# FFN tail-chunk low half moved from Pool to the Vector engine under one counter, Pool's expert loop folded, and the first layer norm's statistics spread over the first attention units

A Trainium2 kernel in raw Bass, reviewed for correctness before it was run.

## The reference

~~~python
import numpy as np
import jax
import jax.numpy as jnp
def _softmax(x, axis=-1):
    return jax.nn.softmax(x, axis=axis)
def _gelu(x):
    return jax.nn.gelu(x, approximate=True)
def _silu(x):
    return jax.nn.silu(x)
def _sigmoid(x):
    return jax.nn.sigmoid(x)
def _layernorm(x, axis=-1, eps=1e-05):
    m = jnp.mean(x, axis=axis, keepdims=True)
    v = jnp.var(x, axis=axis, keepdims=True)
    return (x - m) / jnp.sqrt(v + eps)
def _scatter_add(tgt, idx, src, axis=0):
    return tgt.at[idx].add(src)
def _segment_sum(src, seg, n):
    return jax.ops.segment_sum(src, seg, n)
kernel_name = 'mk_xattn_ffn_d1_seqx_r8_dfa3d9'
def setup_inputs(seed: int=0):
    np.random.seed(seed)
    _w = jnp.asarray
    def _rec_inputs():
        import jax
        import jax.numpy as jnp
        _rk = jax.random.key(seed)
        x = -0.0002928 + 1 * jax.random.normal(jax.random.fold_in(_rk, 1), (8, 256, 128), jnp.float32)
        _lenS = 256 - jax.random.randint(jax.random.fold_in(_rk, 7), (8,), 0, max(1, 256 // 4) + 1, jnp.int32)
        _lenS2 = 256 - jax.random.randint(jax.random.fold_in(_rk, 8), (8,), 0, max(1, 256 // 4) + 1, jnp.int32)
        _ctx_1024P = jax.random.normal(jax.random.fold_in(_rk, 11), (8, 16, 128), jnp.float32)
        _ctx_1024c = jax.random.dirichlet(jax.random.fold_in(_rk, 511), 0.3 * jnp.ones((16,), jnp.float32), (8, 256))
        _ctx_1024t = jnp.einsum('bsk,bkd->bsd', _ctx_1024c, _ctx_1024P)
        _ctx_1024t = _ctx_1024t * jax.lax.rsqrt(jnp.mean(jnp.square(_ctx_1024t)) + 1e-12) * 0.953939
        ctx_1024 = -1.39393e-06 + 0.999914 * (_ctx_1024t + 0.3 * jax.random.normal(jax.random.fold_in(_rk, 611), (8, 256, 128), jnp.float32))
        _validS = jnp.arange(256)[None, :] < _lenS[:, None]
        _validS2 = jnp.arange(256)[None, :] < _lenS2[:, None]
        _causal = jnp.tril(jnp.ones((256, 256), dtype=bool))
        mask_BxSxS2_ik0 = jnp.where(jnp.broadcast_to(_validS2[:, None, :], (8, 256, 256)), 0, 1).astype(jnp.int32)
        return (x, ctx_1024, mask_BxSxS2_ik0)
    x, ctx_1024, mask_BxSxS2_ik0 = _rec_inputs()
    def _L0_xattn_setup():
        import jax, jax.numpy as jnp
        import numpy as np
        B, S, D, H = (2, 256, 128, 16)
        DK = D // H
        def _proj(x, w, b):
            y = jnp.einsum('bsd,ed->bse', x, w) + b
            return y.reshape(x.shape[0], -1, H, DK).transpose(0, 2, 1, 3)
        key = jax.random.key(seed)
        ks = jax.random.split(key, 12)
        scale = 1.0 / np.sqrt(D)
        inp = {'query': jax.random.normal(ks[0], (B, S, D), dtype=jnp.float32), 'key': jax.random.normal(ks[1], (B, S, D), dtype=jnp.float32), 'value': jax.random.normal(ks[2], (B, S, D), dtype=jnp.float32), 'mask': jnp.broadcast_to(jnp.tril(jnp.ones((S, S), dtype=jnp.int32)), (B, S, S)), 'wq': jax.random.normal(ks[3], (D, D), dtype=jnp.float32) * scale, 'bq': jnp.zeros((D,), dtype=jnp.float32), 'wk': jax.random.normal(ks[4], (D, D), dtype=jnp.float32) * scale, 'bk': jnp.zeros((D,), dtype=jnp.float32), 'wv': jax.random.normal(ks[5], (D, D), dtype=jnp.float32) * scale, 'bv': jnp.zeros((D,), dtype=jnp.float32), 'wo': jax.random.normal(ks[6], (D, D), dtype=jnp.float32) * scale, 'bo': jnp.zeros((D,), dtype=jnp.float32)}
        return inp
    _L0_xattn_all = _L0_xattn_setup()
    _L0_xattn_in = {k: v for k, v in _L0_xattn_all.items() if k in ('wq', 'bq', 'wk', 'bk', 'wv', 'bv', 'wo', 'bo')}
    del _L0_xattn_all
    def _L0_ffn_setup():
        import jax, jax.numpy as jnp
        import numpy as np
        B, T, C, E, H = (2, 256, 128, 4, 2730)
        key = jax.random.key(seed)
        ks = jax.random.split(key, 5)
        s = 0.02
        return {'x': jax.random.normal(ks[0], (B, T, C), dtype=jnp.float32), 'gate_w': jax.random.normal(ks[1], (E, C, H), dtype=jnp.float32) * s, 'gate_b': jnp.zeros((E, H), dtype=jnp.float32), 'up_w': jax.random.normal(ks[2], (E, C, H), dtype=jnp.float32) * s, 'up_b': jnp.zeros((E, H), dtype=jnp.float32), 'down_w': jax.random.normal(ks[3], (E, H, C), dtype=jnp.float32) * s, 'down_b': jnp.zeros((E, C), dtype=jnp.float32), 'router_w': jax.random.normal(ks[4], (C, E), dtype=jnp.float32) * s}
    _L0_ffn_all = _L0_ffn_setup()
    _L0_ffn_in = {k: v for k, v in _L0_ffn_all.items() if k in ('gate_w', 'gate_b', 'up_w', 'up_b', 'down_w', 'down_b', 'router_w')}
    del _L0_ffn_all
    return {'x': x, 'ctx_1024': ctx_1024, 'mask_BxSxS2_ik0': mask_BxSxS2_ik0, 'L0_xattn_wq': _L0_xattn_in['wq'], 'L0_xattn_bq': _L0_xattn_in['bq'], 'L0_xattn_wk': _L0_xattn_in['wk'], 'L0_xattn_bk': _L0_xattn_in['bk'], 'L0_xattn_wv': _L0_xattn_in['wv'], 'L0_xattn_bv': _L0_xattn_in['bv'], 'L0_xattn_wo': _L0_xattn_in['wo'], 'L0_xattn_bo': _L0_xattn_in['bo'], 'L0_ffn_gate_w': _L0_ffn_in['gate_w'], 'L0_ffn_gate_b': _L0_ffn_in['gate_b'], 'L0_ffn_up_w': _L0_ffn_in['up_w'], 'L0_ffn_up_b': _L0_ffn_in['up_b'], 'L0_ffn_down_w': _L0_ffn_in['down_w'], 'L0_ffn_down_b': _L0_ffn_in['down_b'], 'L0_ffn_router_w': _L0_ffn_in['router_w']}
def reference(x, ctx_1024, mask_BxSxS2_ik0, L0_xattn_wq, L0_xattn_bq, L0_xattn_wk, L0_xattn_bk, L0_xattn_wv, L0_xattn_bv, L0_xattn_wo, L0_xattn_bo, L0_ffn_gate_w, L0_ffn_gate_b, L0_ffn_up_w, L0_ffn_up_b, L0_ffn_down_w, L0_ffn_down_b, L0_ffn_router_w):
    import jax
    import jax.numpy as jnp
    def _L0_xattn_ref(query, key, value, mask, wq, bq, wk, bk, wv, bv, wo, bo):
        import jax, jax.numpy as jnp
        import numpy as np
        B, S, D, H = (2, 256, 128, 16)
        DK = D // H
        def _proj(x, w, b):
            y = jnp.einsum('bsd,ed->bse', x, w) + b
            return y.reshape(x.shape[0], -1, H, DK).transpose(0, 2, 1, 3)
        q = _proj(query, wq, bq)
        k = _proj(key, wk, bk)
        v = _proj(value, wv, bv)
        scores = jnp.einsum('bhqd,bhkd->bhqk', q, k) / jnp.sqrt(jnp.float32(DK))
        scores = jnp.where(mask[:, None, :, :] == 0, -jnp.inf, scores)
        p_attn = jax.nn.softmax(scores, axis=-1)
        x = jnp.einsum('bhqk,bhkd->bhqd', p_attn, v)
        x = x.transpose(0, 2, 1, 3).reshape(query.shape[0], -1, H * DK)
        return jnp.einsum('bsd,ed->bse', x, wo) + bo
    def _L0_ffn_ref(x, gate_w, gate_b, up_w, up_b, down_w, down_b, router_w):
        import jax, jax.numpy as jnp
        import numpy as np
        B, T, C, E, H = (2, 256, 128, 4, 2730)
        logits = jnp.einsum('btc,ce->bte', x, router_w)
        topk_vals, topk_idx = jax.lax.top_k(logits, 2)
        topk_weights = jax.nn.softmax(topk_vals, axis=-1)
        weights = jnp.sum(jax.nn.one_hot(topk_idx, E, dtype=x.dtype) * topk_weights[..., None], axis=-2)
        gate = jax.nn.silu(jnp.einsum('btc,ech->beth', x, gate_w) + gate_b[None, :, None, :])
        up = jnp.einsum('btc,ech->beth', x, up_w) + up_b[None, :, None, :]
        hidden = gate * up
        expert_out = jnp.einsum('beth,ehc->betc', hidden, down_w) + down_b[None, :, None, :]
        mixed = jnp.einsum('betc,bte->btc', expert_out, weights)
        return mixed
    x = x + _L0_xattn_ref(_layernorm(x, axis=-1), ctx_1024, ctx_1024, mask_BxSxS2_ik0, L0_xattn_wq, L0_xattn_bq, L0_xattn_wk, L0_xattn_bk, L0_xattn_wv, L0_xattn_bv, L0_xattn_wo, L0_xattn_bo)
    x = x + _L0_ffn_ref(_layernorm(x, axis=-1), L0_ffn_gate_w, L0_ffn_gate_b, L0_ffn_up_w, L0_ffn_up_b, L0_ffn_down_w, L0_ffn_down_b, L0_ffn_router_w)
    return x
_drawn_inputs = setup_inputs
def setup_inputs(seed=0):
    import zlib
    import numpy as np
    out = dict(_drawn_inputs(seed))
    spreads = {'L0_xattn_bq': (0.0, 0.287),
     'L0_xattn_bk': (0.0, 0.8),
     'L0_xattn_bv': (0.0, 0.1),
     'L0_xattn_bo': (0.0, 0.1),
     'L0_ffn_gate_b': (0.0, 0.8),
     'L0_ffn_up_b': (0.0, 0.8),
     'L0_ffn_down_b': (0.0, 0.1)}
    factors = {'L0_ffn_gate_w': 3.101, 'L0_ffn_up_w': 3.084, 'L0_ffn_down_w': 2.833}
    for name, (base, spread) in spreads.items():
        noise = np.random.default_rng([zlib.crc32(name.encode()), seed]).standard_normal(out[name].shape)
        drawn = base * np.exp(spread * noise) if base else spread * noise
        out[name] = jnp.asarray(drawn.astype(out[name].dtype))
    for name, factor in factors.items():
        out[name] = (out[name] * factor).astype(out[name].dtype)
    return out
~~~

## The kernel before

This version passed the check below.

Parts that the change does not touch are left out, as marked.

~~~python
from contextlib import ExitStack
import math
import concourse.bass as bass
from concourse import mybir
from concourse.alu_op_type import AluOpType as ALU
ACT = mybir.ActivationFunctionType
AX = mybir.AxisListType
F32, F32R, BF16, I32 = mybir.dt.float32, mybir.dt.float32r, mybir.dt.bfloat16, mybir.dt.int32
P = 128
B, S, D = 8, 256, 128
HEADS, DK = 16, 8
QT = S // P
G = 4
HG = HEADS // G
UNITS = QT * G
TOK = B * S
TILES = TOK // P
E, H = 4, 2730
FULL = H // P
TAIL = H - FULL * P
CH = FULL + 1
WRING = 3
TN = 512
TT = TOK // TN
GT = TN // P
STEPS = CH * TT
LAG = 2
UP0 = 64
SCALE = float(DK) ** -0.5
NEG = -3e38
LEAST = -3e38
EPS = 1e-5
C_ID, C_LOQ, C_LOK, C_HEAD, C_GE, C_GT, C_N = 0, P, P + 1, P + 2, P + 6, P + 22, P + 38
TASKS = [("TX", 1, 0), ("QK0", 2, 0), ("QK1", 3, 0), ("OVT1", 3, 2), ("QK2", 4, 2), ("OT", 5, 2), ("WO", 6, 0), ("QK3", 6, 2), ("V", 7, 0), ("OVT0", 7, 2)]
FRONT = ["TX", "QK0", "QK1", "QK2", "QK3", "V"]
POOL_LESS = G // 2
BACK = ["OVT1", "OT", "WO"]
EARLY = 3
TOP_LOGITS, TOP_WEIGHTS = 11, 16
LAST_TASKS = [("X1T0", 0, 0), ("X1T1", 1, 0), ("X1T2", 2, 0), ("XT0", 3, 0), ("OVT1", 3, 2), ("XT1", 4, 2),
              ("OT", 5, 2), ("WO", 6, 0), ("XT2", 6, 2), ("OVT0", 7, 2)]
FRONT_TASKS = ["TX", "QK0", "QK1", "V", "QK2", "QK3"]
def tasks_of(first, last):
    return LAST_TASKS if last else [t for t in TASKS if not (first and t[0] in BACK)]
def tasks_before(b, first):
    return 0 if first else len(TASKS) * b + len(tasks_of(True, False)) - len(TASKS)
def need(engine, sem, value):
    if not isinstance(value, int) or value > 0:
        engine.wait_ge(sem, value)
def program(nc, x, ctxT, mask, wts, bqk, bv, bo, consts, wfull, wtail, dbT, router, wscratch, out):
    ctx = ExitStack()
    with ctx:
        def sb(name, shape, dt=F32):
            return ctx.enter_context(nc.sbuf_tensor(name, shape, dt))
        def sem(name):
            return ctx.enter_context(nc.semaphore(name))
# ... lines 57 to 125 left out
        bank = [ctx.enter_context(nc.psum_tensor(f"bank{n}", [P, TN], F32)) for n in range(8)]
# ... lines 127 to 149 left out
        s_rsplit, s_centred = sem("router_split"), sem("xn2_centred")
        s_stat2, s_aggr2, s_var2 = sem("stats2_made"), sem("stats2_aggregated"), sem("variance2_made")
        s_rstd2, s_xn2 = sem("rstd2_made"), sem("xn2_made")
        s_xt, s_x1t = sem("last_xn2_transposed"), sem("last_x1_transposed")
        s_xhi, s_xlo = sem("xhi_made"), sem("last_xlo_made")
        s_rt, s_top2, s_rexp = sem("routed"), sem("router_vector_step"), sem("router_exp")
        s_wT, s_wTc, s_wst, s_mixb = sem("mixw_transposed"), sem("mixwT_copied"), sem("mixw_stored"), sem("mixb_loaded")
        s_raw = [sem(f"wraw_loaded{r}") for r in range(WRING)]
        s_rawt = sem("wtail_loaded")
        s_wh, s_w = sem("weights_high_made"), sem("weights_split")
        s_gate, s_up, s_down = sem("gate_done"), sem("up_done"), sem("down_done")
        s_tlo = sem("tail_hidden_low")
        s_silu, s_h, s_hhi, s_hlo = sem("silu_done"), sem("hidden_made"), sem("hidden_high"), sem("hidden_low")
        s_mix, s_add, s_addlast, s_out = sem("expert_mixed"), sem("acc_updated"), sem("last_acc_updated"), sem("out_stored")
        block = ctx.enter_context(nc.Block())
        def grouped(engine):
            def high_rows(g):
                return engine.tensor_tensor(qkhi[g % 2][:, :, :], qkf[g % 2][:, :, :],
                                            cst[:, C_LOQ:C_LOQ + 2].unsqueeze(2).to_broadcast([P, 2, S]), ALU.mult)
            def packed(slot, g):
                return engine.tensor_tensor(qkpack[slot][:, g, :, :], qkf[g % 2][:, :, :],
                                            qkhi[g % 2][:, :, :].bitcast(F32), ALU.subtract)
            def by_head(slot, g):
                return engine.tensor_tensor(qhead[slot][:, g, :, :],
                                            qkpack[slot][:, g, 0, :].bitcast(F32).unsqueeze(1).to_broadcast([P, HG, S]),
                                            cst[:, C_HEAD:C_HEAD + HG].unsqueeze(2).to_broadcast([P, HG, S]), ALU.mult)
            return high_rows, packed, by_head
        def batches(engine, core):
            core(0, 0, 0, True, False)
            with engine.Fori(0, (B - 2) // 2) as i:
                core(2 * i + 1, 1, i, False, False)
                core(2 * i + 2, 0, i + 1, False, False)
            core(B - 1, 1, (B - 1) // 2, False, True)
        def experts(engine, expert):
            expert(0, True)
            with engine.Fori(1, E) as e:
                expert(e, False)
        @block.sync
        def _(sp):
# ... lines 189 to 194 left out
            sp.dma_start(bqk_sb[:, :, :], bqk).then_inc(s_bqk, 16)
            sp.dma_start(x1[:, 2 * QT:TILES, :], by_tile[:, 2 * QT:TILES, :]).then_inc(s_x, 16)
            sp.dma_start(mask_sb[0][:, :, :], mask[0:S, :].rearrange("(t p) k -> p t k", p=P)).then_inc(s_mask[0], 16)
            sp.dma_start(bv_sb[:, :], bv.partition_broadcast(P)).then_inc(s_bvo, 16)
# ... lines 199 to 209 left out
            with sp.Fori(0, (B - 2) // 2) as i:
                load_batch(2 * i + 2, 0)
                load_batch(2 * i + 3, 1)
            def load_chunk(e, c, r, before):
                need(sp, s_w, before)
                sp.dma_start(wraw[r][:, :], wfull[bass.ds((e * FULL + c) * P, P), :]).then_inc(s_raw[r], 16)
            def load_tail(e):
                need(sp, s_w, CH * e)
                sp.dma_start(wtraw[:, :], wtail[bass.ds(e * P, P), :]).then_inc(s_rawt, 16)
            def load_triple(e, c, head, first):
                for r in range(WRING):
                    if head:
# ... lines 222 to 246 left out
        def _(pool):
            pool.memset(expo[:, :], -0.5).then_inc(s_psetup, 1)
            pool.memset(vaug[0][:, :, :, :], 0.0).then_inc(s_psetup, 1)
            pool.wait_ge(s_psetup, 2)
            pool.memset(vaug[0][:, :, :, DK:DK + 1], 1.0).then_inc(s_psetup, 1)
            def reciprocal_deviations(t0, t1, count):
                pool.wait_ge(s_var, count)
                pool.tensor_tensor(rstd[:, t0:t1], mv[:, t0:t1, 1], expo[:, t0:t1], ALU.pow).then_inc(s_rstd, 1)
            reciprocal_deviations(0, QT, 1)
            reciprocal_deviations(QT, 2 * QT, 2)
# ... lines 257 to 276 left out
            for r in range(2):
                pool.memset(htail[r][:, :].bitcast(F32), 0.0).then_inc(s_psetup, 1)
            def qheads(b, slot, second):
                names, base = [t[0] for t in tasks_of(second, False)], tasks_before(b - 1, second)
                for g in range(G):
# ... lines 282 to 289 left out
                add_bias(b)
            qheads(1, 1, True)
            with pool.Fori(0, (B - 2) // 2) as i:
                qheads(2 * i + 2, 0, False)
                qheads(2 * i + 3, 1, False)
            pool.wait_ge(s_var2, 1)
            pool.tensor_tensor(rstd[:, 0:EARLY * GT], mv[:, 0:EARLY * GT, 1], expo[:, 0:EARLY * GT], ALU.pow).then_inc(s_rstd2, 1)
            pool.wait_ge(s_rstd2, 1)
            for k in range(EARLY):
                tiles = slice(GT * k, GT * (k + 1))
                pool.tensor_tensor(xn2[:, tiles, :], x1[:, tiles, :], mv[:, tiles, 0:1].to_broadcast([P, GT, P]),
                                   ALU.subtract).then_inc(s_centred, 1)
                pool.wait_ge(s_centred, k + 1)
                pool.tensor_tensor(xn2[:, tiles, :], xn2[:, tiles, :], rstd[:, tiles].unsqueeze(2).to_broadcast([P, GT, P]),
                                   ALU.mult).then_inc(s_xn2, 1)
            def split(raw, hi, lo, bias, count):
                w = hi.shape[-1]
                pool.tensor_tensor(hi[:, :], raw[:, 0:w], one[:, :].to_broadcast([P, w]), ALU.mult).then_inc(s_wh, 1)
                pool.tensor_copy(bias[:, :], raw[:, w:w + 2])
                pool.wait_ge(s_wh, count)
                pool.tensor_tensor(lo[:, :], raw[:, 0:w], hi[:, :].bitcast(F32), ALU.subtract).then_inc(s_w, 1)
            def add_shares(e, tiles=TT):
                for t in range(tiles):
                    pool.wait_ge(s_mix, TT * e + t + 1)
                    pool.tensor_tensor(acc[:, t, :], acc[:, t, :], mixed[t][:, :], ALU.add).then_inc(s_add, 1)
            def head_chunk(e, r, first):
                pool.wait_ge(s_raw[r], 16 * (FULL // WRING * e + 1))
                if not first:
                    pool.wait_ge(s_down, STEPS * (e - 1) + TT * (FULL - WRING + r) + TT)
                split(wraw[r], whi[r], wlo[r], wbias[r], CH * e + r + 1)
            def expert(e, first, last):
                for r in range(1, WRING):
                    head_chunk(e, r, first)
                if first:
                    pool.wait_ge(s_var2, 2)
                    pool.tensor_tensor(rstd[:, EARLY * GT:TILES], mv[:, EARLY * GT:TILES, 1], expo[:, EARLY * GT:TILES],
                                       ALU.pow).then_inc(s_rstd2, 1)
                    pool.wait_ge(s_top2, TOP_LOGITS)
                    pool.tensor_tensor(second[:, :], euler[:, :], share[:, :], ALU.pow).then_inc(s_rexp, 1)
                else:
                    add_shares(e - 1)
                with pool.Fori(1, FULL // WRING) as i:
                    for r in range(WRING):
                        pool.wait_ge(s_raw[r], 16 * (FULL // WRING * e + i + 1))
                        pool.wait_ge(s_down, STEPS * e + TT * (WRING * i + r - WRING) + TT)
                        split(wraw[r], whi[r], wlo[r], wbias[r], CH * e + WRING * i + r + 1)
                pool.wait_ge(s_rawt, 16 * (e + 1))
                need(pool, s_down, STEPS * e)
                split(wtraw, wthi, wtlo, wtbias, CH * e + CH)
                if not last:
                    head_chunk(e + 1, 0, False)
                for t in range(TT):
                    if t == 0:
                        pool.wait_ge(s_w, CH * e + CH + (0 if last else 1))
                    else:
                        pool.wait_ge(s_tlo, TT * e + t)
                    pool.wait_ge(s_hhi, STEPS * e + TT * FULL + t + 1)
                    pool.tensor_tensor(htail[t % 2][UP0:UP0 + TAIL, :], hid[t % 2][0:TAIL, :],
                                       htail[t % 2][0:TAIL, :].bitcast(F32), ALU.subtract).then_inc(s_tlo, 1)
                pool.wait_ge(s_tlo, TT * e + TT)
            head_chunk(0, 0, True)
            expert(0, True, False)
            with pool.Fori(1, E - 1) as e:
                expert(e, False, False)
            expert(E - 1, False, True)
            add_shares(E - 1, TT // 2)
        @block.scalar
        def _(act):
            def read_task(name, b, first, last, count, fb, fslot, bb):
                if name == "TX":
                    act.wait_ge(s_task, count)
                    act.activation(xnT[:, :], misc[:, 0:S], ACT.Copy).then_inc(s_read, 1)
                elif name[:2] == "QK":
                    g = int(name[2])
                    act.wait_ge(s_task, count)
                    act.wait_ge(s_pack, G * fb + g - 1 - POOL_LESS)
                    for n in range(2):
                        ins = act.activation(qkf[g % 2][:, n, :], misc[:, n * S:(n + 1) * S], ACT.Identity,
                                             bias=bqk_sb[:, n, g:g + 1])
                    ins.then_inc(s_read, 1)
                elif name[:3] == "X1T":
# ... lines 371 to 391 left out
            def copy_ov(count, transposed):
                act.wait_ge(s_pv, count)
                need(act, s_task, transposed)
                act.activation(ov[:, :, :], ovb[:, :], ACT.Copy).then_inc(s_ov, 1)
            def core(b, slot, k, first, last):
                order = tasks_of(first, last)
                base = tasks_before(b, first)
# ... lines 399 to 441 left out
            def finish(n):
# ... lines 443 to 447 left out
                elif n == 3:
                    act.wait_ge(s_xt, 1)
                    act.activation(xhi[TT - 1], bank[5][:, :], ACT.Copy).then_inc(s_xhi, 1)
            def high(c, t, step):
                act.wait_ge(s_h, step + 1)
                need(act, s_down, step - 1)
                if c == FULL:
                    act.activation(htail[t % 2][0:TAIL, :], hid[t % 2][0:TAIL, :], ACT.Copy).then_inc(s_hhi, 1)
                else:
                    act.activation(hhi[t % 2][:, :], hid[t % 2][:, :], ACT.Copy).then_inc(s_hhi, 1)
            def step(c, bias, t, number, first, before):
                rows = TAIL if c == FULL else P
                act.wait_ge(s_gate, number + 1)
                act.activation(gact[t % 2][0:rows, :], bank[t % 2][0:rows, :], ACT.Silu,
                               bias=bias[0:rows, 0:1]).then_inc(s_silu, 1)
                if not first:
                    high(before, (t - 1) % TT, number - 1)
            def expert(e, head):
                def chunk(c, c_is, bias, first_chunk):
                    for t in range(TT):
                        if head and first_chunk:
# ... lines 469 to 480 left out
        def _(dve):
            def statistics(tiles):
                for t in tiles:
                    ins = dve.bn_stats(stat[:, t, :], x1[:, t, :])
                ins.then_inc(s_stat, 1)
            def variances(t0, t1, count):
                dve.wait_ge(s_stat, count - 1)
                for t in range(t0, t1):
                    ins = dve.bn_aggr(mv[:, t, :], stat[:, t, :])
                ins.then_inc(s_stat, 1)
                dve.wait_ge(s_stat, count)
                dve.tensor_scalar(mv[:, t0:t1, 1], mv[:, t0:t1, 1], EPS, None, ALU.add).then_inc(s_var, 1)
            def normalise(b):
                dve.wait_ge(s_rstd, b + 1 if isinstance(b, int) and b < 2 else 3)
                for qt in range(QT):
                    t = QT * b + qt
# ... lines 497 to 508 left out
            def read_task(name, count, fb, fslot, bb):
# ... lines 510 to 523 left out
                elif name[:2] == "XT":
                    k = int(name[2])
                    dve.wait_ge(s_xhi, k + 1)
                    dve.tensor_tensor(xlo[k], misc[:, :], xhi[k].bitcast(F32), ALU.subtract).then_inc(s_read, 1)
                elif name == "WO":
                    dve.wait_ge(s_task, count)
# ... lines 530 to 537 left out
            def variances2(t0, t1, batches_made):
# ... lines 539 to 542 left out
                dve.wait_ge(s_aggr2, 1 if t0 == 0 else 2)
                dve.tensor_scalar(mv[:, t0:t1, 1], mv[:, t0:t1, 1], EPS, None, ALU.add).then_inc(s_var2, 1)
            def core(b, slot, k, first, last):
                order = tasks_of(first, last)
# ... lines 547 to 551 left out
                for u in range(UNITS):
                    n = UNITS * b + u
                    qt = u // G
                    if u == 0 and not last:
                        normalise(b + 1)
                    dve.wait_ge(s_sc, n + 1)
                    need(dve, s_exp, n - 1)
                    if u == 0:
                        dve.wait_ge(s_mb, b + 1)
# ... lines 561 to 567 left out
                    run(u, 0)
                    dve.wait_ge(s_top, n + 1)
                    dve.tensor_scalar(negtop[u % 4][:, :], top[u % 4][:, :], 2.0, -SCALE / 2,
                                      ALU.mult, ALU.mult).then_inc(s_nt, 1)
                    if u == 0 and not first:
                        read_task("OVT0", base, 0, 0, b - 2)
                    if not (first and u < 2):
                        half0(n - 2, u % 2)
                    run(u, 1)
                    if first and u == 2:
                        variances(2 * QT, TILES, 6)
                    if last and u == 0:
                        variances2(0, EARLY * GT, B - QT)
                    if last and u == 1:
                        dve.wait_ge(s_ffnc, 32)
                        dve.tensor_copy(rsplit[:, 0, :], rw[:, :]).then_inc(s_rsplit, 1)
                        dve.wait_ge(s_rsplit, 1)
                        dve.tensor_tensor(rsplit[:, 1, :], rw[:, :], rsplit[:, 0, :].bitcast(F32), ALU.subtract).then_inc(s_rsplit, 1)
                    if u == 4 and not last:
                        bias_mask(b + 1, 1 - slot, k if slot == 0 else k + 1)
                    run(u, 2)
            def half0(m, parity):
                dve.wait_ge(s_pt, 2 * m + 1)
                need(dve, s_pv, m - 1)
                dve.tensor_copy(probT[parity][:, 0:2, :, :], ptb[0][:, :]).then_inc(s_pt0, 1)
            dve.wait_ge(s_x0, 16)
            statistics(range(QT))
            variances(0, QT, 2)
            dve.wait_ge(s_xsecond, 16)
            statistics(range(QT, 2 * QT))
            variances(QT, 2 * QT, 4)
            normalise(0)
            dve.wait_ge(s_x, 16)
            statistics(range(2 * QT, TILES))
            bias_mask(0, 0, 0)
            dve.wait_ge(s_cst, 16)
            high_rows, packed, by_head = grouped(dve)
            for n, g in enumerate((0, 2)):
                dve.wait_ge(s_front_read, g + 1)
                high_rows(g).then_inc(s_qkhi0, 1)
                dve.wait_ge(s_qkhi0, n + 1)
                packed(0, g).then_inc(s_pack0, 1)
                dve.wait_ge(s_pack0, n + 1)
# ... lines 611 to 621 left out
            def finish(n):
# ... lines 623 to 627 left out
                elif n == 2:
                    dve.wait_ge(s_rstd2, 2)
                    for t in range(EARLY * GT, TILES):
                        ins = dve.tensor_scalar(xn2[:, t, :], x1[:, t, :], mv[:, t, 0:1], rstd[:, t:t + 1],
                                                ALU.subtract, ALU.mult)
                    ins.then_inc(s_xn2, 1)
                elif n == 3:
                    dve.wait_ge(s_xhi, TT)
                    dve.tensor_tensor(xlo[TT - 1], bank[5][:, :], xhi[TT - 1].bitcast(F32), ALU.subtract).then_inc(s_xlo, 1)
                    dve.wait_ge(s_psetup, 8)
                    dve.wait_ge(s_ffnc, 32)
# ... lines 639 to 642 left out
            def top_two(n):
                if n == 4:
                    dve.wait_ge(s_rt, 1)
                    logits = bank[6][:, 0:TILES * 2 * E].rearrange("p (t h e) -> p t e h", h=2, e=E)
                    dve.tensor_reduce(lg[:, :, :], logits, AX.X, ALU.add).then_inc(s_top2, 1)
                elif n == 5:
                    dve.wait_ge(s_top2, 1)
                    dve.tensor_tensor(cge[:, :, :, :], other, own, ALU.is_ge).then_inc(s_top2, 1)
                    dve.tensor_tensor(cgt[:, :, :, :], other, own, ALU.is_gt).then_inc(s_top2, 1)
                elif n == 6:
                    dve.wait_ge(s_top2, 3)
                    dve.tensor_reduce(ltop[:, :], lg[:, :, :], AX.X, ALU.max).then_inc(s_top2, 1)
                    dve.tensor_tensor(cge[:, :, :, :], cge[:, :, :, :], before, ALU.mult).then_inc(s_top2, 1)
                    dve.tensor_tensor(cgt[:, :, :, :], cgt[:, :, :, :], after, ALU.mult).then_inc(s_top2, 1)
                elif n == 7:
                    dve.wait_ge(s_top2, 6)
                    dve.tensor_tensor(cge[:, :, :, :], cge[:, :, :, :], cgt[:, :, :, :], ALU.add).then_inc(s_top2, 1)
                    dve.wait_ge(s_top2, 7)
                    dve.tensor_reduce(rank[:, :, :], cge[:, :, :, :], AX.X, ALU.add).then_inc(s_top2, 1)
                elif n == 8:
                    dve.wait_ge(s_top2, 8)
                    dve.scalar_tensor_tensor(out=lg[:, :, :], in0=rank[:, :, :], scalar=1.5, in1=lg[:, :, :],
                                             op0=ALU.is_lt, op1=ALU.mult).then_inc(s_top2, 1)
                    dve.wait_ge(s_top2, 9)
                    dve.tensor_reduce(wsum[:, :], lg[:, :, :], AX.X, ALU.add).then_inc(s_top2, 1)
                    dve.wait_ge(s_top2, 10)
                    dve.scalar_tensor_tensor(out=share[:, :], in0=ltop[:, :], scalar=-2.0, in1=wsum[:, :],
                                             op0=ALU.mult, op1=ALU.add).then_inc(s_top2, 1)
                elif n == 10:
                    dve.wait_ge(s_rexp, 1)
                    dve.scalar_tensor_tensor(out=wexp[:, :, :], in0=rank[:, :, :], scalar=0.5,
                                             in1=second[:, :].unsqueeze(2).to_broadcast([P, TILES, E]),
                                             op0=ALU.is_lt, op1=ALU.max).then_inc(s_top2, 1)
                    dve.tensor_scalar(wsum[:, :], second[:, :], 1.0, None, ALU.add).then_inc(s_top2, 1)
                    dve.wait_ge(s_top2, 13)
                    dve.reciprocal(share[:, :], wsum[:, :]).then_inc(s_top2, 1)
                    dve.scalar_tensor_tensor(out=rank[:, :, :], in0=rank[:, :, :], scalar=1.5, in1=wexp[:, :, :],
                                             op0=ALU.is_lt, op1=ALU.mult).then_inc(s_top2, 1)
                    dve.wait_ge(s_top2, 15)
                    dve.tensor_tensor(mixw[:, :, :].rearrange("p e t -> p t e"), rank[:, :, :],
                                      share[:, :].unsqueeze(2).to_broadcast([P, TILES, E]), ALU.mult).then_inc(s_top2, 1)
                elif n == 11:
                    dve.wait_ge(s_wT, 1)
                    dve.tensor_copy(mixwT[:, :], bank[3][0:E * TILES, 0:P]).then_inc(s_wTc, 1)
            def low(t, step):
                dve.wait_ge(s_hhi, step + 1)
                dve.tensor_tensor(hlo[t % 2][:, :], hid[t % 2][:, :], hhi[t % 2][:, :].bitcast(F32),
                                  ALU.subtract).then_inc(s_hlo, 1)
            def mix(e, t):
                dve.wait_ge(s_down, STEPS * e + TT * FULL + t + 1)
                if t == 0:
                    dve.wait_ge(s_mixb, 16)
                dve.wait_ge(s_add, TT * e + t + 1)
                dve.scalar_tensor_tensor(out=mixed[t][:, :], in0=bank[4 + t][:, :], scalar=db_sb[:, bass.ds(e, 1)],
                                         in1=mixb[:, bass.ds(e * TOK + t * TN, TN)], op0=ALU.add,
                                         op1=ALU.mult).then_inc(s_mix, 1)
            def step(e, c_is, bias, t, number, ups, first_chunk, first, before):
                if first_chunk and t < 2:
                    if not first:
                        dve.wait_ge(s_tlo, TT * e - TT + t + 3)
                elif c_is == FULL and t >= 2:
                    dve.wait_ge(s_tlo, TT * e + t - 1)
                else:
                    need(dve, s_hlo, ups - 2)
                dve.wait_ge(s_silu, number + 1)
                if c_is == FULL:
                    dve.scalar_tensor_tensor(out=hid[t % 2][0:TAIL, :], in0=bank[t % 2][UP0:UP0 + TAIL, :],
                                             scalar=bias[UP0:UP0 + TAIL, 1:2],
                                             in1=gact[t % 2][0:TAIL, :], op0=ALU.add, op1=ALU.mult).then_inc(s_h, 1)
                else:
                    dve.wait_ge(s_up, ups)
                    dve.scalar_tensor_tensor(out=hid[t % 2][:, :], in0=bank[2 + t % 2][:, :],
                                             scalar=bias[:, 1:2], in1=gact[t % 2][:, :],
                                             op0=ALU.add, op1=ALU.mult).then_inc(s_h, 1)
                if before != FULL:
                    low((t - 1) % TT, number - 1)
            def expert(e, head):
                def chunk(c, c_is, bias, first_chunk):
                    for t in range(TT):
                        if head and c_is == 0 and isinstance(c, int):
                            finish(TT * c + t)
                            top_two(TT * c + t)
                        step(e, c_is, bias, t, STEPS * e + TT * c + t, (STEPS - TT) * e + TT * c + t + 1, first_chunk, head,
                             FULL if first_chunk and t == 0 else (c_is if t else 0))
                        if first_chunk and not head:
                            mix(e - 1, t)
                for r in range(WRING):
                    chunk(r, 0, wbias[r], r == 0)
                with dve.Fori(1, FULL // WRING) as i:
                    for r in range(WRING):
                        chunk(WRING * i + r, 0, wbias[r], False)
                chunk(FULL, FULL, wtbias, False)
            experts(dve, expert)
            for t in range(TT):
                mix(E - 1, t)
                if t >= TT // 2:
                    dve.wait_ge(s_mix, TT * (E - 1) + t + 1)
                    dve.tensor_tensor(acc[:, t, :], acc[:, t, :], mixed[t][:, :], ALU.add).then_inc(s_addlast, 1)
        @block.tensor
        def _(pe):
            def run_task(name, count, fb, fslot, fk, bb, bslot):
                need(pe, s_read, count - 1)
                if name == "TX":
                    pe.wait_ge(s_xn, fb + 1)
# ... lines 747 to 749 left out
                elif name[:2] == "QK":
                    g = int(name[2])
                    pe.wait_ge(s_ctx[fslot], 16 * (fk + 1))
                    for n, moving in ((0, xnT), (1, ctx_sb[fslot])):
                        ins = pe.matmul(misc[:, n * S:(n + 1) * S], wqk[:, n, g, :, :].rearrange("p q c -> p (q c)"), moving[:, :], start=True, stop=True)
                    ins.then_inc(s_task, 1)
                elif name == "V":
                    for kt in range(QT):
                        ins = pe.matmul(misc[:, kt * P:(kt + 1) * P], ctx_sb[fslot][:, kt * P:(kt + 1) * P], w4[:, 2, :],
                                        start=True, stop=True)
                    ins.then_inc(s_task, 1)
                elif name[:3] == "OVT":
# ... lines 762 to 807 left out
            def weigh_values(m, slot, u, tiles):
# ... lines 809 to 817 left out
                ins.then_inc(s_pv, 1)
            def core(b, slot, k, first, last):
                order = tasks_of(first, last)
                base = tasks_before(b, first)
# ... lines 822 to 882 left out
            def finish(n, up):
# ... lines 884 to 889 left out
                elif (n, up) == (2, 0):
                    pe.wait_ge(s_rsplit, 2)
                    route(range(EARLY * GT // 2))
                elif (n, up) == (2, 1):
                    pe.wait_ge(s_read, base + 3)
                    last_transposes(misc, x1).then_inc(s_x1t, 1)
                elif (n, up) == (3, 0):
                    route(range(EARLY * GT // 2, EARLY * GT * 3 // 4))
                    pe.wait_ge(s_xn2, TT)
                    last_transposes(bank[5], xn2).then_inc(s_xt, 1)
                    route(range(EARLY * GT * 3 // 4, EARLY * GT))
                    pe.wait_ge(s_xlo, 1)
                    route(range(EARLY * GT, TILES)).then_inc(s_rt, 1)
                elif (n, up) == (4, 1):
                    pe.wait_ge(s_top2, 1)
                elif (n, up) == (5, 0):
                    pe.wait_ge(s_add, TT)
                elif (n, up) == (11, 0):
                    pe.wait_ge(s_top2, TOP_WEIGHTS)
                    pe.wait_ge(s_h, 10)
                    pe.transpose(bank[3][0:E * TILES, 0:P], mixw[:, :, :], ident).then_inc(s_wT, 1)
                elif (n, up) == (11, 1):
                    pe.wait_ge(s_wTc, 1)
            def up_products(dst, hi, lo, t):
                pe.matmul(dst, hi, xhi[t], start=True, stop=False)
                pe.matmul(dst, hi, xlo[t], start=False, stop=False)
                return pe.matmul(dst, lo, xhi[t], start=False, stop=True)
            def full_step(e, c, t):
                return (STEPS - TT) * e + TT * c + t
            def down(c_is, r, t, number, start, mixed_before):
                pe.wait_ge(s_tlo if c_is == FULL else s_hlo, number + 1)
                if start:
                    need(pe, s_mix, mixed_before)
                dst = bank[4 + t][:, :]
                if c_is == FULL:
                    pe.matmul(dst, wthi[:, P:2 * P], htail[t % 2][:, :], start=False, stop=False)
                    pe.matmul(dst, wtlo[:, P:2 * P], htail[t % 2][:, :], start=False, stop=True).then_inc(s_down, 1)
                else:
                    hi, lo = whi[r][:, 2 * P:3 * P], wlo[r][:, 2 * P:3 * P]
                    pe.matmul(dst, hi, hhi[t % 2][:, :], start=start, stop=False)
                    pe.matmul(dst, hi, hlo[t % 2][:, :], start=False, stop=False)
                    pe.matmul(dst, lo, hhi[t % 2][:, :], start=False, stop=False).then_inc(s_down, 1)
            def expert(e, head):
                def chunk(c, c_is, r, kind):
                    for t in range(TT):
                        number = STEPS * e + TT * c + t
                        if t == 0:
                            pe.wait_ge(s_w, CH * e + c + 1)
                        need(pe, s_silu, number - 1)
                        if c_is == FULL or kind == 0 and t < 2 and not head:
                            pe.wait_ge(s_h, number - 1)
                        if head and kind < WRING and isinstance(c, int) and c_is == 0:
                            finish(number, 0)
                        if c_is == FULL:
                            up_products(bank[t % 2][:, :], wthi[:, 0:P], wtlo[:, 0:P], t).then_inc(s_gate, 1)
                        else:
                            up_products(bank[t % 2][:, :], whi[r][:, 0:P], wlo[r][:, 0:P], t).then_inc(s_gate, 1)
                            need(pe, s_h, number - 1)
                            if head and kind < WRING and isinstance(c, int):
                                finish(number, 1)
                            up_products(bank[2 + t % 2][:, :], whi[r][:, P:2 * P], wlo[r][:, P:2 * P], t).then_inc(s_up, 1)
                        td = (t - LAG) % TT
                        if t >= LAG:
                            down(c_is, r, td, TT * e + td if c_is == FULL else full_step(e, c, td), kind == 0, 0 if head else TT * (e - 1) + td + 1)
                        elif kind == 0:
                            if not head:
                                down(FULL, 0, td, TT * e - TT + td, False, 0)
                        else:
                            down(0, (r - 1) % WRING, td, full_step(e, c - 1, td), kind == 1, 0 if head else TT * (e - 1) + td + 1)
                for r in range(WRING):
                    chunk(r, 0, r, r)
                with pe.Fori(1, FULL // WRING) as i:
                    for r in range(WRING):
                        chunk(WRING * i + r, 0, r, 2)
                chunk(FULL, FULL, 0, 2)
            experts(pe, expert)
            for t in range(TT - LAG, TT):
                down(FULL, 0, t, TT * (E - 1) + t, False, 0)
def kernel(x, ctx_1024, mask_BxSxS2_ik0, L0_xattn_wq, L0_xattn_bq, L0_xattn_wk, L0_xattn_bk, L0_xattn_wv,
           L0_xattn_bv, L0_xattn_wo, L0_xattn_bo, L0_ffn_gate_w, L0_ffn_gate_b, L0_ffn_up_w, L0_ffn_up_b,
           L0_ffn_down_w, L0_ffn_down_b, L0_ffn_router_w):
    import numpy as np
    import concourse.bacc as bacc
    from concourse.bass_utils import run_bass_kernel_spmd
    a = lambda v: np.asarray(v)
    x, ctxv, mask = a(x), a(ctx_1024), a(mask_BxSxS2_ik0)
    gw, uw, dw = a(L0_ffn_gate_w), a(L0_ffn_up_w), a(L0_ffn_down_w)
# ... lines 977 to 1012 left out
    for name, v in arrays.items():
        v = np.ascontiguousarray(v)
        fed[f"in_{name}"] = v
        args.append(nc.dram_tensor(f"in_{name}", v.shape, mybir.dt.from_np(v.dtype), kind="ExternalInput").ap())
    args.append(nc.dram_tensor("mixw_scratch", (E * TOK,), F32, kind="Internal").ap())
    args.append(nc.dram_tensor("outT", (P, TOK), F32, kind="ExternalOutput").ap())
# ... lines 1019 to 1022 left out
~~~

## The change

The low half of the 42-row tail chunk is now computed on the Vector engine with the other low halves. `s_hlo` therefore counts every FFN step, and the separate semaphore `s_tlo` goes away. Pool no longer takes part in that low half, so its experts share one body run through `experts(pool, expert)`. The layer-norm statistics of tiles 4 to 15 leave the prologue and run in two parts inside units 1 and 2 of the first batch, with their variances in unit 3.

~~~diff
--- before.py
+++ after.py
@@ -157,9 +157,8 @@
         s_raw = [sem(f"wraw_loaded{r}") for r in range(WRING)]
         s_rawt = sem("wtail_loaded")
         s_wh, s_w = sem("weights_high_made"), sem("weights_split")
         s_gate, s_up, s_down = sem("gate_done"), sem("up_done"), sem("down_done")
-        s_tlo = sem("tail_hidden_low")
         s_silu, s_h, s_hhi, s_hlo = sem("silu_done"), sem("hidden_made"), sem("hidden_high"), sem("hidden_low")
         s_mix, s_add, s_addlast, s_out = sem("expert_mixed"), sem("acc_updated"), sem("last_acc_updated"), sem("out_stored")
         block = ctx.enter_context(nc.Block())
         def grouped(engine):
@@ -311,48 +310,35 @@
             def add_shares(e, tiles=TT):
                 for t in range(tiles):
                     pool.wait_ge(s_mix, TT * e + t + 1)
                     pool.tensor_tensor(acc[:, t, :], acc[:, t, :], mixed[t][:, :], ALU.add).then_inc(s_add, 1)
-            def head_chunk(e, r, first):
-                pool.wait_ge(s_raw[r], 16 * (FULL // WRING * e + 1))
-                if not first:
-                    pool.wait_ge(s_down, STEPS * (e - 1) + TT * (FULL - WRING + r) + TT)
-                split(wraw[r], whi[r], wlo[r], wbias[r], CH * e + r + 1)
-            def expert(e, first, last):
-                for r in range(1, WRING):
-                    head_chunk(e, r, first)
-                if first:
-                    pool.wait_ge(s_var2, 2)
-                    pool.tensor_tensor(rstd[:, EARLY * GT:TILES], mv[:, EARLY * GT:TILES, 1], expo[:, EARLY * GT:TILES],
-                                       ALU.pow).then_inc(s_rstd2, 1)
-                    pool.wait_ge(s_top2, TOP_LOGITS)
-                    pool.tensor_tensor(second[:, :], euler[:, :], share[:, :], ALU.pow).then_inc(s_rexp, 1)
-                else:
-                    add_shares(e - 1)
+            def expert(e, first):
+                def triple(c, head):
+                    for r in range(WRING):
+                        pool.wait_ge(s_raw[r], 16 * (FULL // WRING * e + (0 if head else c // WRING) + 1))
+                        if not head:
+                            pool.wait_ge(s_down, STEPS * e + TT * (c + r - WRING) + TT)
+                        elif not first:
+                            pool.wait_ge(s_down, STEPS * (e - 1) + TT * (FULL - WRING + r) + TT)
+                        split(wraw[r], whi[r], wlo[r], wbias[r], CH * e + c + r + 1)
+                    if head and first:
+                        pool.wait_ge(s_var2, 2)
+                        pool.tensor_tensor(rstd[:, EARLY * GT:TILES], mv[:, EARLY * GT:TILES, 1], expo[:, EARLY * GT:TILES],
+                                           ALU.pow).then_inc(s_rstd2, 1)
+                        pool.wait_ge(s_top2, TOP_LOGITS)
+                        pool.tensor_tensor(second[:, :], euler[:, :], share[:, :], ALU.pow).then_inc(s_rexp, 1)
+                    if head and not first:
+                        add_shares(e - 1)
+                triple(0, True)
                 with pool.Fori(1, FULL // WRING) as i:
                     for r in range(WRING):
                         pool.wait_ge(s_raw[r], 16 * (FULL // WRING * e + i + 1))
                         pool.wait_ge(s_down, STEPS * e + TT * (WRING * i + r - WRING) + TT)
                         split(wraw[r], whi[r], wlo[r], wbias[r], CH * e + WRING * i + r + 1)
                 pool.wait_ge(s_rawt, 16 * (e + 1))
                 need(pool, s_down, STEPS * e)
                 split(wtraw, wthi, wtlo, wtbias, CH * e + CH)
-                if not last:
-                    head_chunk(e + 1, 0, False)
-                for t in range(TT):
-                    if t == 0:
-                        pool.wait_ge(s_w, CH * e + CH + (0 if last else 1))
-                    else:
-                        pool.wait_ge(s_tlo, TT * e + t)
-                    pool.wait_ge(s_hhi, STEPS * e + TT * FULL + t + 1)
-                    pool.tensor_tensor(htail[t % 2][UP0:UP0 + TAIL, :], hid[t % 2][0:TAIL, :],
-                                       htail[t % 2][0:TAIL, :].bitcast(F32), ALU.subtract).then_inc(s_tlo, 1)
-                pool.wait_ge(s_tlo, TT * e + TT)
-            head_chunk(0, 0, True)
-            expert(0, True, False)
-            with pool.Fori(1, E - 1) as e:
-                expert(e, False, False)
-            expert(E - 1, False, True)
+            experts(pool, expert)
             add_shares(E - 1, TT // 2)
         @block.scalar
         def _(act):
             def read_task(name, b, first, last, count, fb, fslot, bb):
@@ -573,10 +559,14 @@
                         read_task("OVT0", base, 0, 0, b - 2)
                     if not (first and u < 2):
                         half0(n - 2, u % 2)
                     run(u, 1)
-                    if first and u == 2:
-                        variances(2 * QT, TILES, 6)
+                    if first and u in (1, 2):
+                        dve.wait_ge(s_x, 16)
+                        middle = (2 * QT + TILES) // 2
+                        statistics(range(2 * QT, middle) if u == 1 else range(middle, TILES))
+                    if first and u == 3:
+                        variances(2 * QT, TILES, 7)
                     if last and u == 0:
                         variances2(0, EARLY * GT, B - QT)
                     if last and u == 1:
                         dve.wait_ge(s_ffnc, 32)
@@ -596,10 +586,8 @@
             dve.wait_ge(s_xsecond, 16)
             statistics(range(QT, 2 * QT))
             variances(QT, 2 * QT, 4)
             normalise(0)
-            dve.wait_ge(s_x, 16)
-            statistics(range(2 * QT, TILES))
             bias_mask(0, 0, 0)
             dve.wait_ge(s_cst, 16)
             high_rows, packed, by_head = grouped(dve)
             for n, g in enumerate((0, 2)):
@@ -683,28 +671,26 @@
                                       share[:, :].unsqueeze(2).to_broadcast([P, TILES, E]), ALU.mult).then_inc(s_top2, 1)
                 elif n == 11:
                     dve.wait_ge(s_wT, 1)
                     dve.tensor_copy(mixwT[:, :], bank[3][0:E * TILES, 0:P]).then_inc(s_wTc, 1)
-            def low(t, step):
+            def low(c, t, step):
                 dve.wait_ge(s_hhi, step + 1)
-                dve.tensor_tensor(hlo[t % 2][:, :], hid[t % 2][:, :], hhi[t % 2][:, :].bitcast(F32),
-                                  ALU.subtract).then_inc(s_hlo, 1)
+                if c == FULL:
+                    dve.tensor_tensor(htail[t % 2][UP0:UP0 + TAIL, :], hid[t % 2][0:TAIL, :],
+                                      htail[t % 2][0:TAIL, :].bitcast(F32), ALU.subtract).then_inc(s_hlo, 1)
+                else:
+                    dve.tensor_tensor(hlo[t % 2][:, :], hid[t % 2][:, :], hhi[t % 2][:, :].bitcast(F32),
+                                      ALU.subtract).then_inc(s_hlo, 1)
             def mix(e, t):
                 dve.wait_ge(s_down, STEPS * e + TT * FULL + t + 1)
                 if t == 0:
                     dve.wait_ge(s_mixb, 16)
                 dve.wait_ge(s_add, TT * e + t + 1)
                 dve.scalar_tensor_tensor(out=mixed[t][:, :], in0=bank[4 + t][:, :], scalar=db_sb[:, bass.ds(e, 1)],
                                          in1=mixb[:, bass.ds(e * TOK + t * TN, TN)], op0=ALU.add,
                                          op1=ALU.mult).then_inc(s_mix, 1)
-            def step(e, c_is, bias, t, number, ups, first_chunk, first, before):
-                if first_chunk and t < 2:
-                    if not first:
-                        dve.wait_ge(s_tlo, TT * e - TT + t + 3)
-                elif c_is == FULL and t >= 2:
-                    dve.wait_ge(s_tlo, TT * e + t - 1)
-                else:
-                    need(dve, s_hlo, ups - 2)
+            def step(c_is, bias, t, number, ups, first, before):
+                need(dve, s_hlo, number - 1)
                 dve.wait_ge(s_silu, number + 1)
                 if c_is == FULL:
                     dve.scalar_tensor_tensor(out=hid[t % 2][0:TAIL, :], in0=bank[t % 2][UP0:UP0 + TAIL, :],
                                              scalar=bias[UP0:UP0 + TAIL, 1:2],
@@ -713,17 +699,17 @@
                     dve.wait_ge(s_up, ups)
                     dve.scalar_tensor_tensor(out=hid[t % 2][:, :], in0=bank[2 + t % 2][:, :],
                                              scalar=bias[:, 1:2], in1=gact[t % 2][:, :],
                                              op0=ALU.add, op1=ALU.mult).then_inc(s_h, 1)
-                if before != FULL:
-                    low((t - 1) % TT, number - 1)
+                if not first:
+                    low(before, (t - 1) % TT, number - 1)
             def expert(e, head):
                 def chunk(c, c_is, bias, first_chunk):
                     for t in range(TT):
                         if head and c_is == 0 and isinstance(c, int):
                             finish(TT * c + t)
                             top_two(TT * c + t)
-                        step(e, c_is, bias, t, STEPS * e + TT * c + t, (STEPS - TT) * e + TT * c + t + 1, first_chunk, head,
+                        step(c_is, bias, t, STEPS * e + TT * c + t, (STEPS - TT) * e + TT * c + t + 1, head and first_chunk and t == 0,
                              FULL if first_chunk and t == 0 else (c_is if t else 0))
                         if first_chunk and not head:
                             mix(e - 1, t)
                 for r in range(WRING):
@@ -732,8 +718,9 @@
                     for r in range(WRING):
                         chunk(WRING * i + r, 0, wbias[r], False)
                 chunk(FULL, FULL, wtbias, False)
             experts(dve, expert)
+            low(FULL, TT - 1, STEPS * E - 1)
             for t in range(TT):
                 mix(E - 1, t)
                 if t >= TT // 2:
                     dve.wait_ge(s_mix, TT * (E - 1) + t + 1)
@@ -913,12 +900,10 @@
             def up_products(dst, hi, lo, t):
                 pe.matmul(dst, hi, xhi[t], start=True, stop=False)
                 pe.matmul(dst, hi, xlo[t], start=False, stop=False)
                 return pe.matmul(dst, lo, xhi[t], start=False, stop=True)
-            def full_step(e, c, t):
-                return (STEPS - TT) * e + TT * c + t
             def down(c_is, r, t, number, start, mixed_before):
-                pe.wait_ge(s_tlo if c_is == FULL else s_hlo, number + 1)
+                pe.wait_ge(s_hlo, number + 1)
                 if start:
                     need(pe, s_mix, mixed_before)
                 dst = bank[4 + t][:, :]
                 if c_is == FULL:
@@ -949,23 +934,23 @@
                                 finish(number, 1)
                             up_products(bank[2 + t % 2][:, :], whi[r][:, P:2 * P], wlo[r][:, P:2 * P], t).then_inc(s_up, 1)
                         td = (t - LAG) % TT
                         if t >= LAG:
-                            down(c_is, r, td, TT * e + td if c_is == FULL else full_step(e, c, td), kind == 0, 0 if head else TT * (e - 1) + td + 1)
+                            down(c_is, r, td, number - LAG, kind == 0, 0 if head else TT * (e - 1) + td + 1)
                         elif kind == 0:
                             if not head:
-                                down(FULL, 0, td, TT * e - TT + td, False, 0)
+                                down(FULL, 0, td, number - LAG, False, 0)
                         else:
-                            down(0, (r - 1) % WRING, td, full_step(e, c - 1, td), kind == 1, 0 if head else TT * (e - 1) + td + 1)
+                            down(0, (r - 1) % WRING, td, number - LAG, kind == 1, 0 if head else TT * (e - 1) + td + 1)
                 for r in range(WRING):
                     chunk(r, 0, r, r)
                 with pe.Fori(1, FULL // WRING) as i:
                     for r in range(WRING):
                         chunk(WRING * i + r, 0, r, 2)
                 chunk(FULL, FULL, 0, 2)
             experts(pe, expert)
             for t in range(TT - LAG, TT):
-                down(FULL, 0, t, TT * (E - 1) + t, False, 0)
+                down(FULL, 0, t, STEPS * (E - 1) + TT * FULL + t, False, 0)
 def kernel(x, ctx_1024, mask_BxSxS2_ik0, L0_xattn_wq, L0_xattn_bq, L0_xattn_wk, L0_xattn_bk, L0_xattn_wv,
            L0_xattn_bv, L0_xattn_wo, L0_xattn_bo, L0_ffn_gate_w, L0_ffn_gate_b, L0_ffn_up_w, L0_ffn_up_b,
            L0_ffn_down_w, L0_ffn_down_b, L0_ffn_router_w):
     import numpy as np
~~~

## The check

The check is the build for the chip, then a run in the instruction-level simulator with its race detector on. The run must end, and the outputs must be finite and agree with the reference within bounds. The ways it can end:

A. it passes
B. a data race: two accesses to the same memory (SBUF, PSUM or DRAM) that nothing orders, a PSUM bank conflict among them
C. a semaphore race: a wait that different increments can meet, or an increment or clear that is not ordered with a wait and can change what the wait sees
D. deadlock or hang: instructions wait on each other for ever, whether the build finds the cycle, the simulator stops, or the run times out
E. NaN or inf turns up in an output or on the way
F. wrong values: finite, but they differ from the reference by more than the check allows
G. a read of memory that was never written or still holds another tile's data, or an access out of bounds
H. the build refuses the kernel: no space, an operand or instruction that the hardware rules do not allow, or a check of the builder such as low-precision accumulation
I. the chip stops the program with an error

## The review, before the run

Constants: FULL=21, TAIL=42, CH=22, TT=4, STEPS=88, LAG=2, E=4.

**`s_hlo` counts.** DVE step k writes `hid` for k and then runs `low` for k-1, which raises `s_hlo` to k. Only step 0 of expert 0 skips it (`head and first_chunk and t == 0`). The closing `low(FULL, TT - 1, STEPS * E - 1)` brings the total to 352. `before` is FULL at t=0 of a later expert's chunk 0 and at t=1..3 of the tail. It is 0 at t=0 of the tail, where chunk 20 precedes. All are right.

**PE waits.** `down` waits `s_hlo >= number + 1` and is passed `number - LAG`. In chunk 0 of expert e at t=0, 88e-2 is tail step 2 of expert e-1. The last two calls pass 350 and 351, so they wait for 351 and 352, both reached.

**Expert boundary, deadlock.** At t=1 of chunk 0, PE waits for `low` of step 88e-1. DVE issues it in step 88e, which needs the gate and up products PE already issued at t=0. It also needs `s_hhi` of 88e, which ACT gives after silu 88e. `mix(e-1, t)` needs tail downs that PE finishes by t=1. Pool's `add_shares(e-1)` needs all four mixes, which need only chunk 0's weights from Pool, already split. No cycle. The final `low` needs `s_hhi` 352; the old Pool loop waited for that value too, so ACT produces it.

**`hid` reuse.** `need(dve, s_hlo, number - 1)` means `low` of number-2 is finished. That `low` waited for ACT's copy, so both readers are done.

**`htail`.** ACT writes rows 0:42 after `need(act, s_down, step - 1)`, so the down of step-2 is over. DVE writes rows 64:106 only after `s_hhi`, and inherits that order. It is also ordered behind Pool's zero fill, by DVE's own `dve.wait_ge(s_psetup, 8)`. PE reads after `s_hlo`. ACT's rewrite of rows 0:42 is ordered behind DVE's read through `s_hlo` to `s_down`.

**Banks.** Gate/up banks and accumulators 4 to 7 keep their `s_silu`, `s_h` and `s_mix` waits. The tail still waits `s_h >= number - 1` before overwriting rows DVE reads.

**Operands.** Both SBUF inputs of the new subtraction start at partition 0, so the two-input quadrant hazard on the Trainium skill's page "VectorE: DVE Perf Modes" does not arise. The output starts at 64 with 42 rows, and the tail `hid` step already shifts from 64 to 0 on DVE. Output dtype matches the Pool version.

**Pool.** `s_w` and `s_wh` advance in the same order as before: heads 0..2, chunks 3..20, tail. Head waits resolve to `16 * (7e + 1)` and to the downs of chunks 18+r of expert e-1. `wthi` is protected by `need(pool, s_down, STEPS * e)`. `s_add` still gains four per expert, then two at the end.

**Statistics.** After the prologue `s_stat` is 4. Units 1 and 2 make it 5 and 6. `variances(2 * QT, TILES, 7)` waits for 6, adds one and waits for 7. Ranges 4:10 and 10:16 cover every tile. `s_x` is waited on before each part. The first user of the third `s_rstd` on DVE is `normalise(2)` in batch 1.

**Least trust.** The third `s_var` now comes in unit 3 rather than unit 2. DVE must first pass `s_sc >= 4`, which needs head group 3, made by Pool in omitted lines. A Pool wait on the third variance between its groups 1 and 3 would deadlock. Such a wait would already have stalled the old kernel's critical path, so it more likely sits after both groups. A wait placed just before `qheads(1, 1, True)` would be harmless: it holds back only batch 1 packing, and ACT first needs that packing (`s_pack >= 3`) at QK2 in unit 4.

Numerics are unchanged: the same subtraction on another engine.

Chances: A 87%, B 3%, C 1%, D 5%, E 0.5%, F 1.5%, G 1%, H 0.8%, I 0.2%.

Forecast: A

## The result

The version passed the check.

## Why

The version passed, and the pass covers the whole change at once. No run with a part left out is shown. The reasons below are read from the code.

**One counter for all FFN steps.** Each expert has STEPS = 22 × 4 = 88 steps. DVE step k calls `low` for k-1, except at the very first step, so `s_hlo` is k after that call. The closing `low(FULL, TT - 1, STEPS * E - 1)` makes it 352. The last two `down` calls on PE pass 350 and 351 and wait for 351 and 352. Without the closing `low`, the counter would stop at 351. PE's last `down` would wait for 352, and DVE, further on in `mix(E - 1, 3)`, would wait for `s_down` 352: a hang (not run).

**PE's step numbers.** The old `full_step` left the tail out. Had it stayed, the first `down` of expert 1 (step 88) would have waited for `s_hlo` 85 instead of 89. The first `low` of expert 0's tail already brings the counter to 85, so PE could have read `hlo` before DVE wrote it (not run). `number - LAG` gives 88 there.

**Expert boundary.** In DVE's code order, step 88e writes `hid`, then runs the last tail `low`, then `mix(e - 1, 0)`. In PE's order, chunk 0 issues the gate and up products at t=0 and t=1 before the `down` of step 88e-1, which waits for `s_hlo` 88e. DVE therefore has the products it needs before PE waits on it. PE needs `s_mix` only from t=2 on. Pool's `add_shares(e - 1)` comes after the splits of chunks 0 to 2, so it holds back no weight of that triple.

**Buffer reuse.** Before ACT writes `hhi` or `htail`, `need(act, s_down, step - 1)` waits for the `down` two steps back. DVE's `low` then waits on `s_hhi`, so `hlo` and rows 64 to 105 of `htail` inherit that order. For `hid`, `need(dve, s_hlo, number - 1)` waits for the `low` two steps back.

**Pool's folded loop.** Splits run in the old order: chunks 0, 1, 2, then 3 to 20, then the tail. `triple` is called only as `triple(0, True)`, so its waits reduce to the old `head_chunk` waits. Its branch for `not head` is never used.

**Statistics.** `s_stat` is 4 after the prologue, 5 and 6 after units 1 and 2. `variances(2 * QT, TILES, 7)` waits for 6, raises it to 7 and waits for 7. With the old 6, the first wait would need only 5, and the wait for 6 after `bn_aggr` could be met by the second part's statistics. The EPS addition could then race with the aggregation (not run).

**Not settled by what is printed.** Pool's third wait on `s_var` stands in left-out lines. It can be no wait that head group 3 depends on, or DVE could not pass its wait for scores in unit 3; that the run ended agrees with this. Whether the change makes the kernel faster is not shown.

## On a chip

The simulator pass does not show timing, float32r accuracy or Vector-engine start-up behaviour on silicon. By the Trainium skill's page "VectorE: DVE Perf Modes", the moved subtraction cannot be the first instruction of the two-instruction hang described there, since both its SBUF inputs start at partition 0. No chip run is shown.

## The review in hindsight

The forecast was right. The step that decided it was walking `s_hlo` with real numbers to 352 and then laying out the expert boundary in each engine's code order, where a merged counter could most easily have closed a cycle.

One argument was weaker than the rest. On the third `s_var` the review said that a wait between Pool's groups 1 and 3 "would already have stalled the old kernel's critical path". That is a likelihood, not an order. In the old code the third variance came in unit 2, ahead of DVE's wait for group 3's scores, so such a wait could have passed before and hung only now. The lines that would settle it are left out, and the review did name this place as the least trusted and kept 5% for a hang.

The reuse of `hlo[t % 2]` against PE's `down` got no line of its own. `need(act, s_down, step - 1)` followed by `s_hhi` closes it.

## What to carry to other kernels

When two semaphores are merged into one, recompute every wait on it in the new numbering and check the last value that is ever reached, the final drain after the loops included. A wait left in the old numbering can be too low and then no longer orders what it was put there to order. When work moves later in one engine's stream, list who waits for its result, and check that none of them must first supply something the moved place depends on.
